# A change to a kernel

A Trainium2 kernel in Tile. Each change is traced through the code before it is run; then its result is given, and at the end why.

## The inputs

The reference program's inputs, by name, type and shape:

~~~text
x: float32 [625, 512]
src: int32 [20625]
dst: int32 [20625]
edge_type_4: int32 [20625]
edge_weight: float32 [20625]
L0_gnn_W_self: float32 [512, 512]
L0_gnn_b_self: float32 [512]
L0_gnn_W_rel: float32 [4, 512, 512]
L0_gnn_b_rel: float32 [4, 512]
L0_gnn_ln1_g: float32 [512]
L0_gnn_ln1_b: float32 [512]
L0_gnn_ln2_g: float32 [512]
L0_gnn_ln2_b: float32 [512]
L0_gnn_W_ffn1: float32 [512, 1024]
L0_gnn_b_ffn1: float32 [1024]
L0_gnn_W_ffn2: float32 [1024, 512]
L0_gnn_b_ffn2: float32 [512]
~~~

## The kernel

This version passes the check below. Parts that the changes do not touch are left out, as marked.

~~~python
from contextlib import ExitStack
import math
import concourse.bass as bass
import concourse.tile as tile
from concourse import mybir
from concourse.masks import make_identity
from concourse._compat import with_exitstack
F32 = mybir.dt.float32
F32R = mybir.dt.float32r
I32 = mybir.dt.int32
BF16 = mybir.dt.bfloat16
AF = mybir.ActivationFunctionType
# ... lines 13 to 16 left out
class EdgePlan:
    def __init__(self, n_nodes, n_tiles, n_free, nb):
# ... lines 19 to 28 left out
        self.inner = [b for b in range(nb) if b not in self.dense]
        self.order = [*self.dense, *self.inner]
        self.each = -(-n_nodes // nb)
        assert self.each < P
        self.first = [b * self.each for b in range(nb)]
        self.size = [min(self.each, n_nodes - n) for n in self.first]
        b0, b1 = self.inner[0], self.inner[-1]
# ... lines 36 to 41 left out
        for k in range(self.groups):
            unit = list(range(self.group0 + EG * k, self.group0 + EG * (k + 1)))
            lo, hi = self.row(window[unit[0]][0]), self.row(window[unit[-1]][1] - 1)
            bs = tuple(b for b in range(lo // P, hi // P + 1) if b in self.inner)
            if len(bs) == 1:
                limits = (bs[0] * P if bs[0] > b0 else 0, (bs[0] + 1) * P if bs[0] < b1 else nb * P)
            else:
                limits = (bs[0] * P + P // 2, bs[1] * P + P // 2)
                assert len(bs) == 2 and limits[0] <= lo and hi < limits[1]
# ... lines 51 to 54 left out
class Plan:
# ... lines 56 to 60 left out
    def op(self, engine, us, fn, after=(), take=(), give=(), lag=0.08, rank=None, order=False, level=None):
        o = Plan.Op()
        o.engine, o.us, o.fn, o.take, o.give, o.lag, o.rank, o.level = engine, us, fn, list(take), list(give), lag, rank, level
        if engine == "PE":
            o.lag = max(lag, Plan.BEHIND)
        o.after = [(a, a.us if order and a.engine == engine else a.us + (0.0 if a.engine == engine == "PE" else a.lag))
# ... lines 67 to 72 left out
    def emit(self):
        for o in reversed(self.ops):
            o.tail = o.us + o.lag + max((b.tail for b in o.nexts), default=0.0)
        order = self.times()
        for o in order:
            if o.fn:
                o.fn()
    def times(self):
        left, order, t = list(self.ops), [], 0.0
        free, buffers, back = {"POOL": 3.0}, dict(self.buffers), []
        ranks = {o: o.rank if o.rank else (4, -o.tail) for o in left}
        key = lambda o: (*(ranks[o] if o.level is None else (o.level, *ranks[o][1:])), o.n)
        while left:
# ... lines 86 to 89 left out
            for o in left:
                if free.get(o.engine, 0.0) > t + 1e-6 or any(buffers[k] < o.take.count(k) for k in o.take):
# ... lines 92 to 96 left out
            for o in can.values():
                if any(buffers[k] < o.take.count(k) for k in o.take):
                    continue
                o.at = t
                for k in o.take:
# ... lines 102 to 105 left out
                order.append(o)
# ... lines 107 to 111 left out
        return order
@with_exitstack
def gnn_layer(ctx, tc, x, edges, edge_groups, firsts, fourths, windows, w_self, w_rel, w_ffn1, w_ffn2, brel_in, rows_in, bf1_in, out, n_edges):
    nc = tc.nc
    N, D = out.shape
    R = w_rel.shape[0]
    F = w_ffn1.shape[1]
    NT = edges.shape[2]
    NB = -(-N // P)
# ... lines 121 to 124 left out
    ep = EdgePlan(N, NT, n_edges - N, NB)
    NG = ep.each
    NC = R * NB
    HOTS = 4
    OUTER = ep.dense
    inner = ep.inner
    B0 = inner[0]
    at_of = {b: n for n, b in enumerate(ep.order)}
    ND = len(OUTER)
    SL = windows.shape[1] // 4
    PE, DVE, ACT = mybir.EngineType.PE, mybir.EngineType.DVE, mybir.EngineType.Activation
    const = ctx.enter_context(tc.tile_pool(name="const", bufs=1))
# ... lines 137 to 165 left out
        nc.sync.dma_start(to, bass.AP(tensor=rows_in.tensor, offset=rows_in.offset + n0,
                                      ap=[[0, P], [1, n1 - n0]]))
# ... lines 168 to 201 left out
    GROUP0, GROUPS = ep.group0, ep.groups
    INNER = len(inner)
# ... lines 204 to 226 left out
    def node_constants():
# ... lines 228 to 231 left out
        for b in range(NB):
            n = ep.size[b]
            nc.vector.tensor_scalar(node_f[:n, at_of[b]:at_of[b] + 1], place[:n], float(ep.first[b]), None, op0=ALU.add)
            if b in inner:
# ... lines 236 to 284 left out
    KEPT = 9
# ... lines 286 to 324 left out
    limits = ep.limits
# ... lines 326 to 357 left out
    before = early.tile([P, 4, NB], F32, name="before")
# ... lines 359 to 367 left out
    def rows_of(table_, at, to, b0=0, b1=NB):
# ... lines 369 to 466 left out
    def group_columns():
# ... lines 468 to 471 left out
        nc.vector.scalar_tensor_tensor(inside, d, float((inner[-1] + 1) * P), wgt_g, op0=ALU.is_lt, op1=ALU.mult)
# ... lines 473 to 477 left out
    QT = 4
    UNIT = SL // 4
# ... lines 480 to 486 left out
    def slot_hots(d, u):
        of = turned_fields[d][:, :, u * UNIT:(u + 1) * UNIT]
        nb_, np_ = UNIT // TB, UNIT // TP
# ... lines 490 to 502 left out
    def slot_sums(d, u, q, low, high, place):
        if (d, u, q) == (d, 0, 0):
            sums_w[OUTER[d]] = const.tile([P, NC, P], F32, tag="sums_w", name=f"sums_w{d}", bufs=2)
# ... lines 506 to 508 left out
        for i in range(QT):
            t = q * QT + i
# ... lines 511 to 513 left out
    def empty_sums(d, u, q, p):
        n0 = 2 * (u * UNIT + q * QT)
        nc.vector.tensor_reduce(
            sums_w[OUTER[d]][:NG + 1, :, n0:n0 + 2 * QT].rearrange("p c (t h) -> p t h c", h=2),
            p[:NG + 1, :QT * 3 * 2 * NC].rearrange("p (t a h c) -> p t h c a", t=QT, a=3, h=2),
# ... lines 519 to 534 left out
    def first_norm(zi, name, got, pool_pow=False):
# ... lines 536 to 540 left out
        def centred():
            got["a"] = edge.tile([P, D], F32, tag="ow", name=f"za_{name}", bufs=OW)
            nc.vector.scalar_tensor_tensor(got["a"], zi, got["mean"], g1_bc, op0=ALU.subtract, op1=ALU.mult)
        def scaled():
            got["x1"] = edge.tile([P, D], F32, tag="ow", name=f"x1_{name}", bufs=OW)
            nc.vector.scalar_tensor_tensor(got["x1"], got["a"], got["t"][:, 1:2], b1_bc, op0=ALU.mult, op1=ALU.add)
        def bias():
# ... lines 548 to 550 left out
        return [("st", "DVE", 0.68, stats_, []), ("mean", "DVE", 0.36, mean_, ["st"])] + rs + [
            ("a", "DVE", 0.70, centred, ["mean"]), ("x1", "DVE", 0.72, scaled, ["a", "r3"]),
            ("bias", "DVE", 0.66, bias, ["x1"])]
# ... lines 554 to 562 left out
    def feed_forward(x1T_b, box, members, name, halves=False):
        cuts = (0, 3 * D // 4, D)
        nn = members[-1][0].stop
        pus = {}
        def up(f):
            pu = pus[f] = ps.tile([P, D], F32, tag="ps", name=f"pu_{name}_{f}")
            for k in range(KD):
                nc.tensor.matmul(pu[:, :nn], w1_sb[:, k, f * P:(f + 1) * P], x1T_b()[:, k, :nn],
                                 start=(k == 0), stop=(k == KD - 1))
        def act(f):
            nc.scalar.activation(box["gT"][:, f, :nn], pus[f][:, :nn], AF.Gelu, bias=bf1[:, f:f + 1])
        def down(i):
            at, zi, xi, store = members[i]
            n = at.stop - at.start
            cols = [slice(*c) for c in zip(cuts, cuts[1:])] if halves else [slice(0, D)]
            po, got = {}, {}
            def part(h, f0, f1):
                c = cols[h]
                w = c.stop - c.start
                if f0 == 0:
                    po[h] = ps.tile([P, D], F32, tag="ps", name=f"po_{name}_{i}_{h}")
                for f in range(f0, f1):
                    nc.tensor.matmul(po[h][:n, :w], box["gT"][:, f, at], w2_sb[:, f, c],
                                     start=(f == 0), stop=(f == KF - 1))
            def summed(h):
                c = cols[h]
                if h == 0:
                    got["y"] = edge.tile([P, D], F32, tag="ow", name=f"y_{name}_{i}", bufs=OW)
                    got["st"] = work.tile([P, 2, 6], F32, tag="bn", name=f"st_y{name}_{i}", bufs=HOTS)
                nc.vector.tensor_add(got["y"][:n, c], po[h][:n, :c.stop - c.start], zi[:n, c])
            def stats_(h):
                nc.vector.bn_stats(got["st"][:n, h, :], got["y"][:n, cols[h]])
            def mean_():
                got["mean"], got["t"] = aggregate(got["st"][:n, :len(cols), :], f"y{name}_{i}")
            def centred():
                got["a"] = edge.tile([P, D], F32, tag="ow", name=f"ya_{name}_{i}", bufs=OW)
                nc.vector.scalar_tensor_tensor(got["a"][:n], got["y"][:n], got["mean"], g2_bc[:n],
                                               op0=ALU.subtract, op1=ALU.mult)
            def scaled():
                for c in (slice(0, 5 * D // 8), slice(5 * D // 8, D)) if halves else cols:
                    nc.vector.scalar_tensor_tensor(got["y"][:n, c], got["a"][:n, c], got["t"][:, 1:2], xi[:n, c],
                                                   op0=ALU.mult, op1=ALU.add)
                    store(got["y"], c)
            n_f = 4 if halves else 2
            parts = [(h, f, f + n_f, n_f * 0.87 * (cols[h].stop - cols[h].start) / D, lambda h=h, f=f: part(h, f, f + n_f))
                     for h in range(len(cols)) for f in range(0, KF, n_f)]
            norm = []
            for h in range(len(cols)):
                w = (cols[h].stop - cols[h].start) / D
                norm.append((f"y{h}", "DVE", 0.66 * w, lambda h=h: summed(h),
                             [f"po{h}", "z"] + ([f"y{h - 1}"] if h else [])))
                norm.append((f"st{h}", "DVE", 0.70 * w, lambda h=h: stats_(h), [f"y{h}"]))
            norm.append(("mean", "DVE", 0.36, mean_, [f"st{h}" for h in range(len(cols))]))
            norm += [] if halves else rsqrt_steps(got, "mean")
            norm.append(("a", "DVE", 0.70, centred, ["mean"]))
            norm += root_steps(got, "mean") if halves else []
            norm.append(("scaled", "DVE", 0.72, scaled, ["a", "r3", "x"]))
            norm.append(("stored", "SP", 0.0, None, ["scaled"]))
            return parts, norm
        return [(lambda f=f: up(f), lambda f=f: act(f)) for f in range(KF)], [down(i) for i in range(len(members))]
    def store_block(b, o, c):
        n, at = ep.size[b], ep.first[b]
        whole = n if n == P else n // 16 * 16
        nc.sync.dma_start(out[at:at + whole, c], o[:whole, c])
        if whole < n:
            nc.scalar.dma_start(out[at + whole:at + n, c], o[whole:n, c])
    MS = 8
    WARM = 8
    ES = 6
    LAND = 3.0
    OHS = 3
    OW = 5
    GT = 2
    GATHER = 1.3
    SLACK = 1.2
    PAUSE = 200
    RUN = 4
    LATER = 0.3
    PARTED = 1, 2
    LA = 3
# ... lines 643 to 650 stand in the diff
        stats = x_stats(0)
        def next_norm(i):
            nonlocal stats
            if i < NB:
                pre_norm(i, stats)
            if i + 1 < NB:
                stats = x_stats(i + 1)
        warm = ps_one.tile([P, D], F32, tag="one", name="warm")
        for _ in range(WARM):
            nc.tensor.matmul(warm, zeros[:, :P], zeros, start=True, stop=True)
        next_norm(0)
        for k, n in ((0, 1), (1, 1), (2, 2)):
            transposed(hT[0][:, k:k + n, :], z[:, 0, k * P:(k + n) * P], f"h0_{k}")
        next_norm(1)
        hots, waiting, later, sums_now = {}, units[:EARLY], [], []
        for r in range(R):
            for i in range(NB):
                def next_transposed():
                    transposed(hT[i + 1], z[:, i + 1, :], f"h{i + 1}")
                    next_norm(i + 2 if i == 0 else i + 3)
                table_rows(r, i, next_transposed if r == 0 and i + 1 < NB else None)
                for d, u, q in sums_now:
                    p = slot_sums(d, u, q, *hots[d, u], ((ps_one, "one"), (ps_acc, "acc"), (ps_add, "add"), (ps_add, "add"))[q % 4])
                    empty_sums(d, u, q, p)
                sums_now = [later.pop(0) for _ in range(min(PER_ROW, len(later)))]
                if r == 0 and i < 3:
                    if i == 0:
                        next_norm(3)
                        find_tiles()
                    rows_of_tiles(2 * i, min(2 * i + 2, NB))
                if (r, i) == (0, 3):
                    find_windows()
                if (r, i) == (1, 0):
                    edge_columns()
                if (r, i) == (1, 1):
                    slot_weights(0, ND)
                    slot_fields()
                if (r, i) == (1, 4):
                    slot_weights(ND, NB)
                    slot_degrees()
                    degrees_turned = relation_degrees()
                if (r, i) == (2, 2):
                    degrees_turned()
                if (r, i) >= (1, 3) and waiting and len(later) + len(sums_now) <= PER_ROW:
                    d, u = waiting.pop(0)
                    if d not in turned_fields:
                        turn_fields(d)
                    hots[d, u] = slot_hots(d, u)
                    later += [(d, u, q) for q in range(UNIT // QT)]
                if (r, i) == (1, NB - 1):
                    group_columns()
                if r == 3 and i < KD:
                    nc.vector.tensor_add(ws_sb[:, i, i * P:(i + 1) * P], ws_sb[:, i, i * P:(i + 1) * P], ident)
                if (r, i) == (3, 0):
                    for g_bc in (g1_bc, g2_bc):
                        nc.vector.tensor_scalar(g_bc, g_bc, 1.0 / RS, None, op0=ALU.mult)
                if (r, i) == FIRST_AT:
                    first_edges()
                    load_first_edges()
                if (r, i) == (2, NB - 1):
                    set_limits(0)
                    set_limits(1)
                    total_outside = count_outside()
            later_loads(r)
        for d, u, q in sums_now + later:
            p = slot_sums(d, u, q, *hots[d, u], ((ps_one, "one"), (ps_acc, "acc"), (ps_add, "add"), (ps_add, "add"))[q % 4])
            empty_sums(d, u, q, p)
        for d in range(ND):
            if d not in turned_fields:
                turn_fields(d)
    early_stack.close()
    edge = ctx.enter_context(tc.tile_pool(name="edge", bufs=3))
    of_sum = ep.of_sum
    together = [[b] for b in ep.order]
    G = 4
    todo = Plan(dict(ms=MS, es=ES, oh=OHS, tr=LA, ps=4, acc=1, one=1, add=2, ow=2 * OW, gT=2 * GT, T=0, low=2))
    op = todo.op
    at_ = {}
    first_ready = op("DVE", 2.4, first_columns, rank=(0.3,), level=6)
    def read_outside():
        at_["outside"] = nc.values_load(n_out[0:1, 0:1], min_val=0, max_val=8 * P * NT)
    own = {}
    for n, b in enumerate(ep.order):
        first, second, added = self_part(b)
        rank = (2, 0.1 * n) if n < len(OUTER) else (5, n)
        s = op("PE", 1.735, first, take=["ps"], rank=rank)
        s = op("PE", 1.735, second, after=[s], give=["T"], lag=0.25, rank=rank)
        own[b] = op("DVE", 0.68, added, after=[s], give=["ps"], rank=(0.6,) if b in OUTER else None)
    shifted = {}
    for n, b in enumerate(ep.order):
        shifted[b] = op("DVE", 0.69, lambda b=b: nc.vector.tensor_add(xs[:, b, :], xs[:, b, :], b2_bc),
                        after=[own[b]], rank=(0.9, n), level=7)
    acc = {}
    adds = {b: [] for b in range(NB)}
    def pause():
        for _ in range(2):
            nc.gpsimd.memset(zeros[:, :PAUSE], 0.0)
    def gather(j, ms):
        ms[j] = edge.tile([P, D], F32, tag="ms", name=f"ms_{j}", bufs=MS)
        nc.gpsimd.indirect_dma_start(
            out=ms[j], out_offset=None, in_=table[:, :],
            in_offset=bass.IndirectOffsetOnAxis(ap=row_i[:, j:j + 1], axis=0))
    def first_row(j, ms, box):
        box["sum"] = ps_add.tile([P, D], F32, tag="add", name=f"ea_{j}")
        nc.scalar.activation(box["sum"], ms[j], AF.Copy, scale=wgt[:, j:j + 1])
    def high(j, box):
        box["high"] = edge.tile([P, D], F32R, tag="es", name=f"eh_{j}", bufs=ES)
        nc.scalar.copy(box["high"], box["sum"])
    def low(j, box):
        box["low"] = edge.tile([P, D], F32R, tag="es", name=f"el_{j}", bufs=ES)
        nc.vector.tensor_sub(box["low"], box["sum"], box["high"].bitcast(F32))
    def parted(k, units):
        return k % PARTED[1] < PARTED[0] and k + 3 < len(units)
    def row_added(j, ms, box, parts):
        k, q = divmod(j - GROUP0, EG)
        to = box["sum"]
        if q == EG - 1 and not parts:
            to = edge.tile([P, D], F32, tag="es", name=f"es_{j}", bufs=ES)
        nc.vector.scalar_tensor_tensor(to, ms[j], wgt_g[:, k, q - 1:q], box["sum"], op0=ALU.mult, op1=ALU.add)
        box["sum"] = to
    def edge_hots(bs, units, ohs):
        ng, j = len(units), units[0][0]
        ohs[0] = edge.tile([P, G, P], F32R, tag="oh", name=f"oh_{j}", bufs=OHS)
        d, row = (dst_f, node_row[:, bs[0] * P:(bs[0] + 1) * P]) if len(bs) == 1 else (dst_mod, node_row[:, :P])
        d = d[:, j:j + EG * ng].rearrange("p (k q) -> p k q", q=EG)[:, :, 0]
        nc.vector.tensor_tensor(
            ohs[0][:, :ng, :], d.unsqueeze(2).to_broadcast([P, ng, P]),
            row.unsqueeze(1).to_broadcast([P, ng, P]), op=ALU.is_equal)
    def edge_sum(bs, k, q, last, ohs, box):
        first = k == 0
        if first:
            acc[bs] = ps_acc.tile([P, D], F32, tag="acc", name=f"acc{bs[0]}_{len(bs)}")
            if len(bs) == 1:
                nc.tensor.matmul(acc[bs], deg_T[:, bs[0] - B0, :], brel, start=True, stop=False)
                first = False
        if "low" in box:
            nc.tensor.matmul(acc[bs], ohs[0][:, q, :], box["high"], start=first, stop=False)
            nc.tensor.matmul(acc[bs], ohs[0][:, q, :], box["low"], start=False, stop=last)
        else:
            nc.tensor.matmul(acc[bs], ohs[0][:, q, :].bitcast(F32), box["sum"], start=first, stop=last)
    def add_first(b, q, ms):
        nc.vector.scalar_tensor_tensor(z[:, b, :], ms[-b, q], x_on[:, b - B0, q:q + 1], z[:, b, :], op0=ALU.mult, op1=ALU.add)
    def gather_first(b, q, ms):
        ms[-b, q] = edge.tile([P, D], F32, tag="ms", name=f"ms_first{b}_{q}", bufs=MS)
        nc.gpsimd.indirect_dma_start(
            out=ms[-b, q], out_offset=None, in_=table[:, :],
            in_offset=bass.IndirectOffsetOnAxis(ap=x_row[:, b - B0, q:q + 1], axis=0))
    def add_to(b, of, rows_):
        nc.vector.scalar_tensor_tensor(z[rows_, b, :], of()[rows_, :], rdeg[rows_, at_of[b]:at_of[b] + 1], z[rows_, b, :],
                                       op0=ALU.mult, op1=ALU.add)
    H = P // 2
    ms = {}
    g_last, g_before, n = None, None, 0
    for bs, units_ in of_sum.items():
        m, k0 = None, 0
        for b in inner:
            if bs == ((b, b + 1) if b < inner[-1] else (b,)):
                for q in range(EG - 1):
                    g_last = op("POOL", GATHER, lambda b=b, q=q: gather_first(b, q, ms), after=[g_last, first_ready],
                                take=["ms"], lag=LAND, order=True, rank=(0, n))
                    adds[b].append(op("DVE", 0.75, lambda b=b, q=q: add_first(b, q, ms), after=[g_last, own[b]],
                                      give=["ms"], lag=SLACK, rank=(0.3, n)))
        for k, unit in enumerate(units_):
            box, needs, got = {}, [], []
            rank = (0, n)
            if k % G == 0:
                k0 = k
                some = units_[k:k + G]
                ohs = [None]
                hots_op = op("DVE", 0.17 * len(some) + 0.03, lambda bs=bs, some=some, ohs=ohs: edge_hots(bs, some, ohs),
                             after=[g_before], take=["oh"], rank=(0.5, n), level=0.01)
            for j in unit:
                if n and n % RUN == 0:
                    g_last = op("POOL", 0.5, pause, after=[g_last], order=True, rank=rank)
                g_before = g_last
                g_last = op("POOL", GATHER, lambda j=j: gather(j, ms), after=[g_last], take=["ms"], lag=LAND, order=True,
                            rank=rank)
                got.append(g_last)
                n += 1
            h = None
            for q, (j, g) in enumerate(zip(unit, got)):
                whole = q == len(unit) - 1
                if q == 0:
                    h = op("ACT", 0.69, lambda j=j, box=box: first_row(j, ms, box), after=[g],
                           take=["add"], give=["ms"], lag=SLACK, rank=rank)
                else:
                    parts = parted(k, units_)
                    h = op("DVE", 0.75, lambda j=j, box=box, parts=parts: row_added(j, ms, box, parts), after=[g, h],
                           take=["es"] if whole and not parts else [],
                           give=["ms"] + (["add"] if whole and not parts else []), lag=LATER, rank=rank, level=0.2)
                    if whole and parts:
                        h = op("ACT", 0.65, lambda j=j, box=box: high(j, box), after=[h], take=["es"], rank=rank, level=6)
                        h = op("DVE", 0.7, lambda j=j, box=box: low(j, box), after=[h], take=["es"], give=["add"], rank=rank, level=0.1)
            end = unit is units_[-1]
            parts = parted(k, units_)
            m = op("PE", (0.47 if parts else 0.87) + (0.87 if k == 0 and len(bs) == 1 else 0.0), lambda bs=bs, k=k, q=k - k0, end=end, ohs=ohs, box=box: edge_sum(bs, k, q, end, ohs, box),
                   after=[h, hots_op, m], take=["acc"] if k == 0 else [],
                   give=["es"] * (1 + parts) + (["oh"] if unit is some[-1] else []), lag=0.25, rank=rank, level=0.6)
        for q, b in enumerate(bs):
            half_ = slice(0, P) if len(bs) == 1 else slice(H, P) if q == 0 else slice(0, H)
            m = op("DVE", 0.72, lambda b=b, bs=bs, half_=half_: add_to(b, lambda: acc[bs], half_),
                   after=[m, own[b]], give=["acc"] if b == bs[-1] else [], rank=(0.3, n), level=0.45)
            adds[b].append(m)
    def chunk_load(b, c, n):
        t = edge.tile([P, CH, D], F32, tag="tr", name=f"tr_{b}_{c}", bufs=LA)
        kept.update({(b, c + k): t[:, k, :] for k in range(n)})
        nc.sync.dma_start(t[:NG + 1, :n, :], table[c * P:(c + n) * P, :].rearrange("(k p) d -> p k d", p=P)[:NG + 1])
    def chunk_sum(b, c, first, last):
        if first:
            acc[b,] = ps_one.tile([P, D], F32, tag="one", name=f"acc{b}")
        nc.tensor.matmul(acc[b,], sums_w[b][:NG + 1, c, :], kept[(b, c) if (b, c) in kept else c][:NG + 1],
                         start=first, stop=last)
    m, ld, t, here = {b: None for b in OUTER}, None, None, {}
    summed, h, e = {}, None, None
    def weights_of(d):
        nonlocal h, e
        for i, (dd, u) in enumerate(units):
            if dd != d or i < EARLY:
                continue
            box = {}
            free = m[OUTER[d - 2]] if d >= 2 and u == 0 else None
            h = op("DVE", 2.9, lambda d=d, u=u, box=box: box.update(hots=slot_hots(d, u)), after=[h], take=["low"],
                   rank=(0.55, i), level=0.4)
            for q in range(UNIT // QT):
                mm = op("PE", 0.33, lambda d=d, u=u, q=q, box=box: box.update(p=slot_sums(d, u, q, *box["hots"], (ps, "ps"))),
                        after=[h, e, free], take=["ps"], give=["low"] if q == UNIT // QT - 1 else [], lag=0.25,
                        rank=(2, 1 + 0.01 * i), level=0.55)
                e = op("DVE", 0.57, lambda d=d, u=u, q=q, box=box: empty_sums(d, u, q, box["p"]), after=[mm], give=["ps"],
                       rank=(0.5, i), level=0.4)
            summed[d] = e
    stay, i = list(range(NC - KEPT, NC)), 0
    for d, b in enumerate(OUTER):
        weights_of(d)
        order = (*stay, *range(NC - KEPT)) if d != 1 else (*range(NC - KEPT), *stay)
        for c in order:
            if c not in stay and (b, c) not in here:
                n = min(CH, NC - KEPT - c)
                ld = op("SP", 0.3, lambda b=b, c=c, n=n: chunk_load(b, c, n), after=[ld], take=["tr"], lag=6.2, order=True,
                        rank=(0, i))
                here.update({(b, c + k): ld for k in range(n)})
            first, last = m[b] is None, c == order[-1]
            m[b] = op("PE", 0.87, lambda b=b, c=c, first=first, last=last: chunk_sum(b, c, first, last),
                      after=[m[b], here.get((b, c)), summed.get(d)], take=["one"] if first else [],
                      give=["tr"] if (b, c) in here and (c % CH == CH - 1 or c == NC - KEPT - 1) else [], lag=0.25,
                      rank=(2, 2 + 0.01 * i), level=4.5)
            if i == 8:
                t = op("PE", 0.1, lambda: total_outside(), after=[m[b], first_ready], take=["ps"], give=["ps"], lag=2.0, rank=(2, 2.085))
            if i == 16:
                op("PE", 0.1, read_outside, after=[t, m[b]], rank=(2, 2.165), level=0.45)
            i += 1
    for b in OUTER:
        adds[b].append(op("DVE", 0.72, lambda b=b: add_to(b, lambda: acc[b,], slice(0, P)),
                          after=[m[b], own[b]], give=["one"], rank=(0.4,)))
    turned = {}
    sums_done = {}
    x1T = {}
    def copy_turned(p, b):
        x1T[b] = const.tile([P, KD, P], F32, tag="T", name=f"x1T_{b}", bufs=NB)
        nc.scalar.copy(x1T[b], p[0])
    for b in range(NB):
        got, dep = {}, adds[b]
        steps = first_norm(z[:, b, :], b, got, pool_pow=(b == inner[-1]))
        made = {}
        for name, eng, us, fn, needs in steps:
# ... lines 915 to 921 stand in the diff
        turned[b] = op("ACT", 0.62, lambda p=p, b=b: copy_turned(p, b), after=[t], take=["T"], give=["ps"], rank=None)
        sums_done[b] = made["bias"]
    d_last = down_last = None
    turned_g2, root_of = [], const.tile([P, 1], F32, name="root_of")
    for blocks in together:
        members, n = [], 0
        last = blocks == together[-1]
        for b in blocks:
            nb_ = ep.size[b]
            members.append((slice(n, n + nb_), z[:, b, :], xs[:, b, :], lambda o, c, b=b: store_block(b, o, c)))
            n += nb_
        box = {}
        def new_gT(box=box, name=blocks[0]):
            box["gT"] = edge.tile([P, KF, P], F32, tag="gT", name=f"gT_{name}", bufs=GT)
        ups, downs = feed_forward(lambda b=blocks[0]: x1T[b], box, members, blocks[0], halves=last)
        gel = []
        for f, (up, act) in enumerate(ups):
            d_last = op("PE", 1.66 if len(blocks) > 1 else 0.89,
                        (lambda up=up, new_gT=new_gT: (new_gT(), up())) if f == 0 else up,
                        after=[turned[b] for b in blocks] + [d_last], take=["ps"] + (["gT"] * 2 if f == 0 else []),
                        give=["T"] if f == KF - 1 else [], rank=None, level=4.5)
            gel.append(op("ACT", 0.46 if len(blocks) > 1 else 0.37, act, after=[d_last], give=["ps"], rank=None))
        if last:
            turned_g2 = [op("DVE", 0.4, lambda: nc.vector.tensor_scalar(g2_bc, g2_bc, -RS / 2, None, op0=ALU.mult),
                            after=turned_g2),
                         op("ACT", 1.5, lambda: nc.scalar.activation(root_of, ones, AF.Sqrt), after=gel)]
        for i, (parts, norm) in enumerate(downs):
            made, d = {}, d_last
            behind = down_last
            for h, f0, f1, us, fn in parts:
                d = op("PE", us, fn, after=gel[f0:f1] + [d, behind], take=["ps"] if f0 == 0 else [],
                       give=["gT"] * (2 // len(downs)) if f1 == KF and h == parts[-1][0] else [], rank=None)
                made[f"po{h}"] = down_last = d
            made["z"] = sums_done[blocks[i]]
# ... lines 956 to 962 stand in the diff
    with tc.manual_schedule(engines={PE, DVE, ACT, mybir.EngineType.Pool, mybir.EngineType.SP}):
        todo.emit()
    with tc.If(at_["outside"] > 0):
        dg = const.tile([P, NB], F32, name="dg_all")
        nc.vector.memset(dg, 0.0)
        nc.vector.memset(z, 0.0)
        nc.vector.tensor_scalar(g2_bc, g2_bc, -2 / RS, None, op0=ALU.mult)
        with tc.For_i(0, NT, 1) as j:
            gi = const.tile([P, 1], I32, name="gi")
            nc.vector.tensor_copy(gi, row_i[:, bass.ds(j, 1)])
            gw = const.tile([P, 2], F32, name="gw")
            nc.vector.tensor_copy(gw[:, 0:1], ed[:, 1, bass.ds(j, 1)])
            gm = edge.tile([P, D], F32, tag="ow", name="gm", bufs=OW)
            nc.gpsimd.indirect_dma_start(
                out=gm, out_offset=None, in_=table[:, :],
                in_offset=bass.IndirectOffsetOnAxis(ap=gi[:, 0:1], axis=0))
            gt = const.tile([P, 1], I32, name="gt")
            nc.vector.tensor_scalar(gw[:, 1:2], typ_f[:, bass.ds(j, 1)], float(NP), float(NG), op0=ALU.mult, op1=ALU.add)
            nc.vector.tensor_copy(gt, gw[:, 1:2])
            gb = edge.tile([P, D], F32, tag="ow", name="gb", bufs=OW)
            nc.gpsimd.indirect_dma_start(
                out=gb, out_offset=None, in_=table[:, :],
                in_offset=bass.IndirectOffsetOnAxis(ap=gt[:, 0:1], axis=0))
            nc.vector.tensor_add(gm, gm, gb)
            nc.vector.tensor_copy(gw[:, 1:2], wgt[:, bass.ds(j, 1)])
            go = edge.tile([P, NP], F32, tag="gT", name="go", bufs=GT)
            nc.vector.tensor_scalar(go, node_row, gw[:, 0:1], gw[:, 1:2],
                                    op0=ALU.is_equal, op1=ALU.mult)
            pd = ps.tile([P, D], F32, tag="ps", name="pd")
            for b in range(NB):
                pg = ps_one.tile([P, D], F32, tag="one", name=f"pg{b}")
                nc.tensor.matmul(pg[:NG], go[:, b * NG:(b + 1) * NG], gm, start=True, stop=True)
                nc.vector.tensor_add(z[:NG, b, :], z[:NG, b, :], pg[:NG])
                nc.tensor.matmul(pd[:NG, b:b + 1], go[:, b * NG:(b + 1) * NG], ones, start=True, stop=True)
            nc.vector.tensor_add(dg[:NG], dg[:NG], pd[:NG, :NB])
        nc.vector.tensor_scalar(dg, dg, 1.0, None, op0=ALU.max)
        nc.vector.reciprocal(dg, dg)
        with tc.For_i(0, NB, 1) as b:
            xb = edge.tile([P, D], F32, tag="ms", name="xb", bufs=MS)
            nc.sync.dma_start(xb, x[bass.ds(b * NG, P), :])
            st = work.tile([P, 6], F32, tag="bn", name="st_again", bufs=HOTS)
            nc.vector.bn_stats(st, xb)
            mean, rt = aggregate(st, "x_again")
            rsqrt_pow(rt)
            zb = edge.tile([P, D], F32, tag="ms", name="zb", bufs=MS)
            nc.vector.tensor_scalar(zb, xb, mean, 0.0, op0=ALU.subtract, op1=ALU.max)
            nc.vector.tensor_add(xb, xb, b2_bc)
            hT_ = const.tile([P, KD, P], F32, tag="T", name="hT_again", bufs=NB)
            transposed(hT_, zb, "h_again")
            pz = ps.tile([P, D], F32, tag="ps", name="pz_again")
            for k in range(KD):
                nc.tensor.matmul(pz, hT_[:, k, :], ws_sb[:, k, :], start=(k == 0), stop=(k == KD - 1))
            nc.vector.scalar_tensor_tensor(zb, pz, rt[:, 1:2], bself_bc, op0=ALU.mult, op1=ALU.add)
            rd = work.tile([P, 1], F32, tag="rd", name="rd")
            nc.vector.tensor_copy(rd, dg[:, bass.ds(b, 1)])
            ext = edge.tile([P, D], F32, tag="ms", name="ext", bufs=MS)
            nc.vector.tensor_copy(ext, z[:, bass.ds(b, 1), :].rearrange("p b d -> p (b d)"))
            nc.vector.scalar_tensor_tensor(zb, ext, rd, zb, op0=ALU.mult, op1=ALU.add)
            got = {}
            for _, _, _, step, _ in first_norm(zb, "again", got):
                step()
            x1T_ = const.tile([P, KD, P], F32, tag="T", name="x1T_again", bufs=NB)
            transposed(x1T_, got["x1"], "x1_again")
            box = {"gT": edge.tile([P, KF, P], F32, tag="gT", name="gT_again", bufs=GT)}
            ups, downs = feed_forward(
                lambda: x1T_, box,
                [(slice(0, P), zb, xb, lambda o, c: nc.sync.dma_start(out[bass.ds(b * NG, NG), :], o[:NG]))], "again")
            for up, act in ups:
                up()
                act()
            for parts, norm in downs:
                for *_, step in parts:
                    step()
                for _, _, _, step, _ in norm:
                    if step:
                        step()
_WS = ["L0_gnn_W_self", "L0_gnn_W_rel", "L0_gnn_W_ffn1", "L0_gnn_W_ffn2"]
_ROWS = ["L0_gnn_b_self", "L0_gnn_ln1_g", "L0_gnn_ln1_b", "L0_gnn_ln2_g",
         "L0_gnn_ln2_b", "L0_gnn_b_ffn2"]
_OUTS = [((625, 512), "float32")]
def kernel(**inputs):
# ... lines 1044 to 1051 left out
    def tiled(v, fill):
        v = _np.concatenate([v, _np.full(nt * P - n_edges, fill, v.dtype)])
        v = v.reshape(nt, P).copy()
        at = slice(ep.group0, ep.group0 + EG * ep.groups)
        v[at] = v[at].reshape(ep.groups, P, EG).transpose(0, 2, 1).reshape(EG * ep.groups, P)
# ... lines 1057 to 1059 left out
    ep = EdgePlan(n_nodes, nt, n_edges - n_nodes, -(-n_nodes // P))
    fields = _np.stack([padded(a["src"], 0), padded(a["dst"], n_nodes - 1), padded(a["edge_type_4"], 0),
                        padded(a["edge_weight"], 0).view(_np.int32)], axis=1)
    fields = fields[ep.group0 * P:(ep.group0 + EG * ep.groups) * P].reshape(ep.groups * P, 4 * EG)
# ... lines 1064 to 1075 left out
    brel = _np.pad(a["L0_gnn_b_rel"], ((0, 0), (0, (P - ep.each - 1) * a["x"].shape[1])))
# ... lines 1077 to 1090 left out
~~~

## The check

Each version is built for the chip and then run in the instruction-level simulator with its race detector on. The run must end, and the outputs must be finite and agree with the reference within bounds. A version can fail by a data race, a semaphore race, a deadlock, NaN or inf, wrong values, a read of memory that it has not written, or a refusal by the build. The simulator fills memory that was never written with NaN and refuses most reads of bytes that still belong to an earlier tile. Tile gives a tile its slot at its first write; tiles of one tag take their slots in the order in which the code first writes them, while other ready work may be reordered; a deadlock over slots is found when the kernel is built.

## Change 1, to the kernel above

~~~diff
--- before.py
+++ after.py
@@ -643,8 +643,8 @@
     CH = 2
     FIRST_AT = (2, 3)
     units = [(d, u) for d in range(ND) for u in range(SL // UNIT)]
-    EARLY = 5
-    PER_ROW = 2
+    EARLY = 7
+    PER_ROW = 3
     with tc.manual_schedule(engines={PE, DVE, ACT, mybir.EngineType.Pool}):
         nc.scalar.activation(gelu_of, ones, AF.Gelu)
         node_constants()
@@ -915,7 +915,7 @@
             made[name] = op(eng, us, fn, after=[made[a] for a in needs] if needs else dep + [own[b]],
                             lag=1.0 if name == "x1" and b != inner[-1] else 0.08, take=["ow"] * (2 if name in ("a", "x1") else 0),
                             give=["ow"] * {"x1": 2, "bias": 1}.get(name, 0),
-                            rank=(0.4,) if b in OUTER and name != "bias" else None)
+                            rank=(0.4, b), level=None if name == "bias" else 0.05)
         p = [None]
         t = op("PE", 0.46, lambda got=got, p=p, b=b: p.__setitem__(0, turn(got["x1"], f"x1_{b}")),
                after=[made["x1"]], take=["ps"], give=["ow"], rank=(1,))
@@ -956,7 +956,7 @@
             made["x"] = shifted[blocks[i]]
             for name, eng, us, fn, needs in norm:
                 made[name] = op(eng, us, fn, after=[made[a] for a in needs] + (turned_g2 if last and name == "mean" else []),
-                                take=["ow"] * (2 if name in ("y0", "a") else 0),
+                                level=0.15 if name[0] == "y" else None, take=["ow"] * (2 if name in ("y0", "a") else 0),
                                 give=["ps"] if name[0] == "y" else ["ow"] * 4 if name == "stored" else [], rank=None)
             if not last:
                 turned_g2.append(made["a"])
~~~

### Trace

1. The diff, hunk by hunk.
   - Hunk 1: `EARLY` 5 to 7 and `PER_ROW` 2 to 3. These drive `units[:EARLY]`, `waiting`, `later`, `sums_now`, the hot tiles of `slot_hots`, the PSUM tags `one`, `acc`, `add`, and `weights_of`.
   - Hunk 2: the steps of `first_norm` get `rank=(0.4, b)` and `level=0.05` except `bias`. It touches only the order in `Plan.times`, hence the first writes of tag `ow`.
   - Hunk 3: the `y0`, `y1` steps get `level=0.15`. Order only; tags `ow` and `ps`.

2. Does `EARLY` agree on both sides? `waiting = units[:EARLY]` takes indices 0 to 6, and `weights_of` skips `i < EARLY`. Each unit is therefore summed once, provided the row loop empties `waiting`. `UNIT = SL // 4`, so `SL // UNIT` is 4 when SL divides by 4; with ND dense blocks there are 4·ND units. For ND = 3, seven of twelve are early and (1,3) and (2,0) to (2,3) are left.

3. Does the row loop drain seven units? With 625 nodes NB is 5. From (1,3), a trip emits `sums_now`, pops up to three, and then takes a unit if `len(later) + len(sums_now) <= PER_ROW`. UNIT//QT is not printed as a number; `empty_sums` writes columns 2·(u·UNIT+q·QT) up to 128, so SL is at most 64, UNIT 16, and four parts per unit.
   - (1,3): takes unit 0, later 4.
   - (1,4): now 3, later 1, total 4 > 3; none taken.
   - (2,0): emits 3, now 1, later 0; takes unit 1, later 4.
   - (2,1): emits 1, now 3, later 1; none.
   - (2,2): unit 2. (2,4): unit 3. (3,1): unit 4. (3,3): unit 5.
   - (3,4): total 4; none. This assumes R = 4, which `edge_type_4` and `r == 3` suggest.

   Under that count one unit, index 6, would stay in `waiting` and be skipped by `weights_of`.

4. That count is checked against the old constants: `PER_ROW` 2, four parts. (1,3) unit 0; (1,4) now 2, later 2, total 4, none; (2,0) emits 2, now 2, later 0, total 2, unit 1; (2,2), (2,4), (3,1) give units 2, 3, 4. Five units, exactly the old `EARLY`, with (3,3) free. With three per row the pace is still one unit per two trips, because four parts leave a remainder of one: trips (1,3), (2,0), (2,2), (2,4), (3,1), (3,3), since (1,4) to (2,0) is one trip apart. The trips from (1,3) are twelve: indices 0, 2, 4, 6, 8, 10 take a unit.

5. Is the four-part size firm? SL's value is hidden. With two parts (UNIT 8), total after a take is 2 <= 3 and every trip takes one, so seven finish easily. Columns: `p[:NG+1]` has NG+1 = 126 rows and the destination is `[P, NC, P]`, a 128-column tile; slots with two halves each cover n0 to n0+2·QT. `chunk_sum` uses `sums_w[b][:NG + 1, c, :]` whole, all 128 columns, so every column must be written. Hence 2·SL = 128, SL = 64, UNIT = 16, four parts. NC = R·NB = 20 and `p[:, :QT*3*2*NC]` = 480 of 512 floats, which fits a bank and supports R = 4.

6. What follows if unit 6 is left out? Nothing printed after the loop visits `waiting`: the tail runs `for d, u, q in sums_now + later`, then `turn_fields`. Unit 6 is (1,2). `sums_w[OUTER[1]]` is made at (1,0,0), unit 4, taken at (3,1). Columns 64 to 95 of that tile are never written by `empty_sums`. `chunk_sum` for block `OUTER[1]` then reads all columns as stationary operand: never-written SBUF, filled with NaN. An initial memset could stand in left-out lines 506 to 508; then the result would be wrong values instead.

7. Hunk 2's order: `a` and `x1` take two `ow` each of 2·OW = 10; `x1` returns two, the transpose one, `bias` one. Could early norms strand slots? Each needs `adds` and `own` of its own block, and `Plan.times` places an op only when its counts are free, as the `buffers[k] < o.take.count(k)` line says. The three-way `one`, `acc`, `add`, `add` rotation by `q % 4` is unaffected.

8. Hunk 3: `y0` still takes two `ow`, under the same counter, and its PSUM read waits on `po`. Nothing is reordered across a data edge.

9. Weighing: the skipped unit is certain for these constants and is met before the stores; order changes show no fault. The forecast is that `chunk_sum` reads never-written columns of `sums_w`, a read of unwritten memory.

Verdict before the run: it reads memory that it has not written, or goes out of bounds (chance of passing: 10 in 100).

### Result

The version read memory that it had not written, or went out of bounds.

~~~text
RuntimeError: Attempt to read data for sbuf tensor sums_w1_703 (id: 115) accessed memory that's partially uninitialized
~~~

## Trying a fix

Steps 3 and 6 found this: `sums_w1` is the tile of `OUTER[1]`, partly unwritten because index 6 stays in `waiting`. A repair must sum whatever remains there before `early_stack.close()`; draining it after the row loop keeps `EARLY = 7` and `PER_ROW = 3`.

~~~diff
--- before.py
+++ after.py
@@ -719,4 +719,9 @@
             if d not in turned_fields:
                 turn_fields(d)
+        for d, u in waiting:
+            hots[d, u] = slot_hots(d, u)
+            for q in range(UNIT // QT):
+                p = slot_sums(d, u, q, *hots[d, u], ((ps_one, "one"), (ps_acc, "acc"), (ps_add, "add"), (ps_add, "add"))[q % 4])
+                empty_sums(d, u, q, p)
     early_stack.close()
     edge = ctx.enter_context(tc.tile_pool(name="edge", bufs=3))
~~~

The added loop writes the four missing column ranges of `sums_w1` before any `chunk_sum`, and every unit is summed once. By then all earlier parts are emitted, so its hot tiles and PSUM tags reuse finished slots, and its fields are turned. The order in `Plan.times` stays as it was built. The remaining risk is a fault of the second or third hunk that the early stop hid, such as a race over `ow`; it seems small. Chance of passing: 86 in 100.

The patched version passed the check.

The run confirms that summing the left-over unit after the row loop cures the fault; the patched version was not run on a chip. The lines of `slot_hots` that make its hot tiles are left out, so the claim that they reuse finished slots rests on this pass and not on printed code. All three hunks stay; the tail gives up interleaving unit 6 with table rows. "A repair must sum whatever remains there before `early_stack.close()`" is too strong: with `EARLY = 6`, `weights_of` would sum unit 6 after it. No run tested hunks 2 and 3 alone.

## Why change 1 failed

The deciding rule is the code's: `weights_of` skips each unit with `i < EARLY`, so each of those must be summed before it. The row loop takes a unit only while `len(later) + len(sums_now) <= PER_ROW`, and raising `PER_ROW` to 3 did not quicken the takes. Before the change five units fitted `EARLY = 5`, with a trip to spare.

A chip would be harmed too (not run): 32 nodes of that block would get sums weighted by whatever bytes those columns held.

The trace in hindsight. Steps 3 and 6 decided it, and the trip counts in steps 3 and 4 hold when recounted. Step 1 is loose: `bias` too gets `rank=(0.4, b)`, and only its level stays None, which does not touch this fault. Step 5 inferred SL = 64 from printed shapes, since its value is not printed. Step 6 left open a memset in left-out lines; the failing run shows that none covered the bytes that were read. The trace named no second fault, and the pass of the patched version shows none.

To carry over. When a change raises a count that one loop must consume and another loop skips, run the consuming loop's admission test trip by trip to its end and check that nothing is left over.
